# A change to a kernel

A Trainium2 kernel in raw Bass. Each change is traced through the code before it is run; then its result is given, and at the end why.

## The inputs

The reference program's inputs, by name, type and shape:

~~~text
x: float32 [4, 256, 256]
ctx_1024: float32 [4, 4096, 256]
L0_xattn_Wq1: float32 [256, 512]
L0_xattn_Wk1: float32 [256, 512]
L0_xattn_Wv1: float32 [256, 512]
L0_xattn_Wk2: float32 [256, 512]
L0_xattn_Wv2: float32 [256, 512]
L0_xattn_Wo: float32 [512, 256]
L0_xattn_bo: float32 [256]
L0_attn_ln_w: float32 [256]
L0_attn_ln_b: float32 [256]
L0_attn_r_w1: float32 [256, 128]
L0_attn_r_b1: float32 [128]
L0_attn_r_w2: float32 [128, 1]
L0_attn_r_b2: float32 [1]
L0_attn_Wq: float32 [256, 256]
L0_attn_bq: float32 [256]
L0_attn_Wk: float32 [256, 256]
L0_attn_bk: float32 [256]
L0_attn_Wv: float32 [256, 256]
L0_attn_bv: float32 [256]
L0_attn_Wo: float32 [256, 256]
L0_attn_bo: float32 [256]
L0_attn_in_w: float32 [256, 1024]
L0_attn_conv_w: float32 [512, 4]
L0_attn_conv_b: float32 [512]
L0_attn_xproj_w: float32 [512, 48]
L0_attn_dt_w: float32 [16, 512]
L0_attn_dt_b: float32 [512]
L0_attn_A_log: float32 [512, 16]
L0_attn_Dp: float32 [512]
L0_attn_out_w: float32 [512, 256]
L0_ffn_router_w: float32 [8, 256]
L0_ffn_w_gate: float32 [8, 512, 256]
L0_ffn_w_up: float32 [8, 512, 256]
L0_ffn_w_down: float32 [8, 256, 512]
~~~

## The kernel

This version passes the check below. Parts that the changes do not touch are left out, as marked.

~~~python
from contextlib import ExitStack
import numpy as np
import concourse.bass as bass
from concourse import mybir
F32 = mybir.dt.float32
F32R = mybir.dt.float32r
ALU = mybir.AluOpType
ACT = mybir.ActivationFunctionType
AX_X = mybir.AxisListType.X
P = 128
B, N1, D = 4, 256, 256
N2 = 4096
DC = D // P
QT = N1 // P
TT = B * QT
# ... lines 16 to 23 left out
TOP = N1 // 4
NS = N1 - TOP
HC = P // AHD
RH = D // 2
DIN = 2 * D
CT = DIN // P
DS, DCONV = 16, 4
# ... lines 31 to 53 left out
class Norm:
# ... lines 55 to 68 left out
    def normalize(self, dve, calls, x, out):
        n, done = self.n, self.done
        at = calls * self.per_call
# ... lines 72 to 77 left out
        dve.tensor_scalar(self.var[:, :], self.agg[:, :, 1], EPS, None, ALU.add).then_inc(done, 1)
# ... lines 79 to 89 left out
        for t in range(n):
            dve.tensor_scalar(out[:, t, :], x[:, t, :], self.agg[:, t, 0:1], self.rstd[:, t:t + 1],
                              ALU.subtract, ALU.mult).then_inc(done, 1)
# ... lines 93 to 97 left out
def cross_attention(nc, x, ctxT, w, X1, ident, psum):
    wq, wk1, wk2, wv1, wv2, wo, bo = (w[n] for n in ("Wq1", "Wk1", "Wk2", "Wv1", "Wv2", "Wo", "bo"))
    ctx, sems = ExitStack(), []
    with ctx:
        def sb(name, shape, dt=F32):
            return ctx.enter_context(nc.sbuf_tensor(name, shape, dt))
        def sem(name):
            sems.append(ctx.enter_context(nc.semaphore(name)))
            return sems[-1]
        ones = sb("xa_ones", [P, P], F32R)
        ctx_hi = sb("xa_ctx_hi", [P, DC, N2], F32R)
        with nc.sbuf_tensor("xa_ctx_in", [P, DC, N2], F32) as ctx_in:
            pass
        ctx_lo = sb("xa_ctx_lo", [P, DC, N2], F32R)
        with nc.sbuf_tensor("xa_xl_T", [P, DC, B * N1], F32) as xl_T:
# ... lines 113 to 123 left out
        with nc.sbuf_tensor("xa_xl", [P, TT, D], F32) as xl:
# ... lines 125 to 175 left out
        out_projected = sem("xa_out_projected")
        x1_done = sem("xa_x1_done")
        S, M, KQ, O = psum[:, 0:4, :], psum[:, 4:6, :], psum[:, 6, :], psum[:, 7, :]
# ... lines 179 to 212 left out
        def _(sp):
            sp.dma_start(X1[:, :, :], x.rearrange("b (t p) d -> p (b t) d", p=P)).then_inc(x_loaded, 16)
            sp.dma_start(bo_sb, bo.rearrange("(a d) -> a d", a=1).broadcast_to([P, D])).then_inc(x_loaded, 16)
# ... lines 216 to 253 left out
        def _(pool):
# ... lines 255 to 260 left out
            def split_chunk(b, c):
                at = slice(c * KG, (c + 1) * KG)
                pool.wait_ge(ctx_hi_done, b * CHUNKS + c + 1)
                pool.tensor_tensor(ctx_lo[:, :, at], ctx_in[:, :, at],
                                   ctx_hi[:, :, at].bitcast(F32), ALU.subtract).then_inc(ctx_split, 1)
            def split_weights(v):
                pool.wait_ge(w_hi_done, v + 1)
                pool.tensor_tensor(w_lo[:, :, :, :].rearrange("p k c n -> p (k c n)"), w_raw,
                                   w_hi[:, :, :, :].rearrange("p k c n -> p (k c n)").bitcast(F32),
                                   ALU.subtract).then_inc(w_split, 1)
            def split_values_weights(c):
                pool.wait_ge(wv_hi_done, c + 1)
                pool.tensor_tensor(wv_lo[:, :, :, :].rearrange("p k c n -> p (k c n)"), wv_raw,
                                   wv_hi[:, :, :, :].rearrange("p k c n -> p (k c n)").bitcast(F32),
                                   ALU.subtract).then_inc(wv_split, 1)
# ... lines 276 to 281 left out
            for t in range(TT):
                pool.tensor_tensor(X1[:, t, :], X1[:, t, :], bo_sb, ALU.add).then_inc(bias_added, 1)
# ... lines 284 to 293 left out
        def _(act):
            def split_weights(v):
# ... lines 296 to 298 left out
                nc.scalar.activation(w_hi[:, :, :, :].rearrange("p k c n -> p (k c n)"), w_raw,
                                     ACT.Copy).then_inc(w_hi_done, 1)
            def split_values_weights(c):
# ... lines 302 to 304 left out
                nc.scalar.activation(wv_hi[:, :, :, :].rearrange("p k c n -> p (k c n)"), wv_raw,
                                     ACT.Copy).then_inc(wv_hi_done, 1)
            def split_chunk(b, c):
                at = slice(c * KG, (c + 1) * KG)
                act.wait_ge(ctx_loaded[c], b * 16 + 16)
                nc.scalar.activation(ctx_hi[:, :, at], ctx_in[:, :, at], ACT.Copy).then_inc(ctx_hi_done, 1)
            def store_q_hi(v):
                act.wait_ge(q_projected, v + 1)
                nc.scalar.activation(q_hi[:, v % 2, :], q_bank(v)[:, 0:N1], ACT.Copy).then_inc(q_hi_done, 1)
# ... lines 314 to 319 left out
            def store_values(c, j):
# ... lines 321 to 323 left out
                nc.scalar.activation(vals[:, 2 * j:2 * j + 2, :],
                                     v_bank(c, j).rearrange("p (t e) -> p t e", t=2), ACT.Copy).then_inc(v_stored, 1)
# ... lines 326 to 347 left out
            for u, d in steps():
# ... lines 349 to 363 left out
                if d == 4 and u % PAIRS == 2 and u + 2 < U:
                    b = u // PAIRS + 1
                    act.wait_ge(k_projected, (u + 1) * NG + 1)
                    nc.scalar.activation(own_hi[:, :, :], xl_T[:, :, b * N1:(b + 1) * N1],
                                         ACT.Copy).then_inc(own_hi_done, 1)
# ... lines 369 to 371 left out
        def _(dve):
# ... lines 373 to 378 left out
            def split_own(b):
                latents = slice(b * N1, (b + 1) * N1)
                dve.wait_ge(own_hi_done, b + 1)
                dve.tensor_tensor(own_lo[:, :, latents], xl_T[:, :, latents], own_hi[:, :, :].bitcast(F32),
                                  ALU.subtract).then_inc(own_split, 1)
            def split_q(v):
                dve.wait_ge(q_hi_done, v + 1)
                dve.tensor_tensor(q_lo[:, v % 2, :], q_bank(v)[:, 0:N1], q_hi[:, v % 2, :].bitcast(F32),
                                  ALU.subtract).then_inc(q_split, 1)
# ... lines 388 to 395 left out
            def reduce_max(v, g, qt):
                dve.wait_ge(max_scored, (v * NG + g) * QT + qt + 1)
                dve.tensor_reduce(maxes[:, qt, :, g:g + 1], max_banks(v, g, qt)[:, :, 0:group_keys(g)[1]], AX_X,
                                  ALU.max).then_inc(max_reduced, 1)
            def reduce_rows(v):
                dve.wait_ge(max_reduced, (v + 1) * NG * QT)
# ... lines 402 to 405 left out
            def add_probs(u, j):
                n = u * HG + j
                dve.wait_ge(exp_done, n + 1)
                if j == 1:
                    if u > 0:
                        dve.wait_ge(sums_ready, u)
                    dve.tensor_tensor(prob_sum[:, :], probs[:, (n - 1) % RING, :], probs[:, n % RING, :],
                                      ALU.add).then_inc(summed, 1)
                else:
                    dve.wait_ge(summed, sums_done(n) - 1)
                    dve.tensor_tensor(prob_sum[:, :], prob_sum[:, :], probs[:, n % RING, :],
                                      ALU.add).then_inc(summed, 1)
# ... lines 418 to 420 left out
            def normalize(u):
# ... lines 422 to 425 left out
                if b > 0 and p == 0:
                    dve.wait_ge(out_projected, b)
                dve.tensor_tensor(heads_T[:, p, :], O[:, 0:N1], inv_sum[:, :], ALU.mult).then_inc(o_normalized, 1)
            def add_output(b):
                dve.wait_ge(out_projected, b + 1)
                dve.tensor_tensor(X1[:, b * QT:(b + 1) * QT, :], KQ.rearrange("p (t d) -> p t d", t=QT),
                                  X1[:, b * QT:(b + 1) * QT, :], ALU.add).then_inc(x1_done, 1)
# ... lines 433 to 484 left out
        def _(pe):
# ... lines 486 to 612 left out
            def project_output(b):
# ... lines 614 to 620 left out
                i.then_inc(out_projected, 1)
# ... lines 622 to 633 left out
            for u, d in steps():
                v = u + 1
                following = v < U
                if following and d == 0:
                    project_queries(v)
                    project_keys(v, 0, v * NG * QT, values)
# ... lines 640 to 643 left out
                if following:
                    score_for_max(v, d, 0, values)
                    maxima = (v * NG + d) * QT + 1
# ... lines 647 to 664 left out
            project_output(B - 1)
# ... lines 666 to 670 left out
def mixer(nc, w, X1, ident, psum):
    ctx = ExitStack()
    with ctx:
        def sb(name, shape, dt=F32):
            return ctx.enter_context(nc.sbuf_tensor(f"mx_{name}", shape, dt))
        def sem(name):
            return ctx.enter_context(nc.semaphore(f"mx_{name}"))
        NT = B * NS
        HT = NT // 2
        TH, HB, NH = TT // 2, B // 2, B * N1 // 2
        RINGS, DECAYS, LEAD = 5, 2, 2
        OWN = [s for s in range(DS) if s % 3 == 2]
        LOW = 64
        VD = AHD + 1
        def take(area, at, *dims):
            n = 1
            for d in dims:
                n *= d
# ... lines 689 to 694 stand in the diff
        th = take(rows_area, 0, CT, NT)
        z = take(rows_area, 2048, 2, NH)
        inner = take(rows_area, 3072, 2, NH)
        score = take(rows_area, 4096, B * N1)
        ties = take(rows_area, 5120, TT, N1)
        xn = take(rows_area, 7168, TT, D)
        xn_T = take(rows_area, 9216, DC, B * N1)
        zt = take(rows_area, 11264, 2, 2 * NS)
        c_area = sb("c_area", [P, len(OWN) * NT])
        c_rows = take(c_area, 0, len(OWN), NT)
        e = take(c_area, 0, 2, AH, TOP)
        o = take(c_area, 2048, 2, AH, AHD)
        o_T = take(c_area, 2560, 2, DC, P)
        drive_area = sb("drive", [P, RINGS * NT])
        drive = [take(drive_area, i * NT, NT) for i in range(RINGS)]
        in_w = take(drive_area, 0, DC, 2 * DIN)
        wq = take(drive_area, 2048, DC, D)
        wk = take(drive_area, 2560, DC, D)
        wv = take(drive_area, 3072, DC, D)
        xc = sb("xc", [P, CT, NT])
# ... lines 715 to 721 stand in the diff
        delta = sb("delta", [P, CT, NT])
        proj = sb("proj", [RANK, NT])
        parts = sb("parts", [P, NT], F32R)
        pick = sb("pick", [P, RANK], F32R)
        lnw = sb("lnw", [P, D])
        lnb = sb("lnb", [P, D])
        rw1 = sb("rw1", [P, DC, RH])
        rb1 = sb("rb1", [P, 1])
        rb1_root = sb("rb1_root", [P, 1])
        rw2 = sb("rw2", [P, 1])
        rb2 = sb("rb2", [P, 1])
        wo = sb("wo", [P, DC, D])
        bq = sb("bq", [P, DC])
        bk = sb("bk", [P, DC])
        bv = sb("bv", [1, D])
        bo = sb("bo", [P, D])
        conv_w = sb("conv_w", [P, CT, DCONV])
        conv_b = sb("conv_b", [P, CT])
        xproj_w = sb("xproj_w", [P, CT, RANK])
        dt_w = sb("dt_w", [DTR, DIN])
        dt_b = sb("dt_b", [P, CT])
        a_log = sb("a_log", [P, CT, DS])
        a_neg = sb("a_neg", [P, CT, DS])
        skip = sb("skip", [P, CT])
        out_w = sb("out_w", [P, CT, D])
# ... lines 747 to 765 left out
        before = sb("before", [P, P])
        earlier = sb("earlier", [P, QT, N1])
        columns = sb("columns", [P, N1])
        q_T = sb("q_T", [P, DC, B, TOP])
        k_T = sb("k_T", [P, DC, B, TOP])
        head_mask = sb("head_mask", [P, HC])
        k_heads = [sb(f"k_heads{i}", [P, DC, HC, TOP]) for i in range(2)]
        v2 = sb("v2", [P, B, AH // 2, 2, VD])
# ... lines 774 to 776 left out
        banks = [psum[:, i, :] for i in range(8)]
# ... lines 778 to 868 left out
        attended = sem("attended")
        zeroed = sem("zeroed")
        c_spread = sem("c_spread")
        decay_done = sem("decay_done")
        drive_done = sem("drive_done")
        scanned = sem("scanned")
        read_out_v = sem("read_out_v")
        read_out_p = sem("read_out_p")
        summed = sem("summed")
# ... lines 878 to 884 stand in the diff
        GROUPS = ((0, 1), (1, 4), (4, 8), (8, 16))
        def pool_reads(n):
            return n // DS * len(OWN) + sum(s < n % DS for s in OWN)
        def half(b):
            return slice((b % 2) * TOP, (b % 2 + 1) * TOP)
        def rest(b):
            return slice((1 - b % 2) * TOP, (2 - b % 2) * TOP)
        block = ctx.enter_context(nc.Block())
        @block.sync
        def _(sp):
# ... lines 895 to 917 left out
            sp.dma_start(out_w[:, :, :], w["out_w"].rearrange("(c p) k -> p c k", p=P)).then_inc(ss_loaded, 16)
# ... lines 919 to 931 left out
            sp.wait_ge(z_done, 2 * CT)
            load_b(3)
            sp.wait_ge(attended, B)
            for k, s in enumerate(OWN):
                sp.dma_start(c_rows[:, k, :], scratch[DS + s:DS + s + 1, :].broadcast_to([P, NT])
                             ).then_inc(c_loaded[k], 16)
        @block.gpsimd
        def _(pool):
# ... lines 940 to 950 left out
            pool.affine_select(out=earlier[:, :, :], in_=earlier[:, :, :], compare_op=ALU.is_gt, fill=0.0,
                               base=0, pattern=[[P, QT], [-1, N1]], channel_multiplier=1).then_inc(masked, 1)
# ... lines 953 to 964 left out
            for b in range(B):
                if b >= 2:
                    pool.wait_ge(a_scored, b - 1)
                for c in range(DC):
                    pool.tensor_tensor(k_heads[b % 2][:, c, :, :],
                                       k_T[:, c, b, :].unsqueeze(1).broadcast_to([P, HC, TOP]),
                                       head_mask[:, :].unsqueeze(2).broadcast_to([P, HC, TOP]),
                                       ALU.mult).then_inc(k_heads_done, 1)
            for ct in range(CT):
                pool.wait_ge(delta_done, ct + 1)
                pool.tensor_tensor(dx[:, ct, :], delta[:, ct, :], xc[:, ct, :], ALU.mult).then_inc(dx_done, 1)
                if ct == 0:
                    pool.wait_ge(z_done, 2 * CT)
                    pool.wait_ge(dx_done, 1)
                    for n in range(LEAD):
                        pool.wait_ge(b_loaded[n], 16)
                        pool.tensor_tensor(drive[n][:, :], dx[:, 0, :], b_rows[:, n, :], ALU.mult).then_inc(drive_done, 1)
            pool.wait_ge(dx_done, CT)
            def make_drive(n):
                ct, s = n // DS, n % DS
# ... lines 985 to 988 left out
                pool.tensor_tensor(drive[n % RINGS][:, :], dx[:, ct, :], b_rows[:, s, :], ALU.mult).then_inc(drive_done, 1)
            for n in range(CT * DS):
                s = n % DS
                if n + LEAD < CT * DS:
                    make_drive(n + LEAD)
                if s in OWN:
                    if n < DS:
                        pool.wait_ge(c_loaded[OWN.index(s)], 16)
# ... lines 997 to 1002 stand in the diff
            nc.scalar.activation(root_var[:, :, :], var[:, :, :], ACT.Sqrt).then_inc(root_done, 1)
            def store_xn_T(t):
                act.wait_ge(xn_transposed, t + 1)
                nc.scalar.activation(xn_T[:, :, t * P:(t + 1) * P],
                                     banks[t][:, 0:DC * P].rearrange("p (c q) -> p c q", c=DC),
                                     ACT.Copy).then_inc(xn_T_stored, 1)
            def store_z(h):
                act.wait_ge(hidden, h + 1)
# ... lines 1011 to 1019 left out
            def add_normed(t):
                act.wait_ge(gain_ready, 2)
                act.wait_ge(scaled, t + 1)
                nc.scalar.activation(X1[:, t, :], X1[:, t, :], ACT.Identity, bias=shift[:, t:t + 1],
# ... lines 1024 to 1034 left out
            def store_perm_T(b):
                act.wait_ge(perm_transposed, b + 1)
                nc.scalar.activation(perm_T[:, b, :, :], banks[(2, 3, 6, 7)[b]][:, :].rearrange(
                    "p (a t) -> p a t", a=2), ACT.Copy).then_inc(perm_T_stored, 1)
            def store_xi(n):
                ct, h = n // 2, n % 2
                act.wait_ge(inner_projected, n + 1)
                nc.scalar.activation(xi[:, ct, HB * h:HB * (h + 1), DCONV - 1:],
                                     banks[n % 2][:, 0:HT].rearrange("p (b t) -> p b t", b=HB),
                                     ACT.Copy).then_inc(xi_stored, 1)
            def conv_tanhs(ct):
                act.wait_ge(conv_done, ct + 1)
                nc.scalar.activation(th[:, ct, :], xc[:, ct, :], ACT.Tanh).then_inc(conv_tanh, 1)
            def store_qk(c):
                act.wait_ge(qkv_loaded, 16 * QKV)
                act.wait_ge(qk_projected, 2 * c + 1)
                nc.scalar.activation(q_T[:, c, :, :], banks[4 + 2 * c][:, 0:B * TOP].rearrange("p (b q) -> p b q", b=B),
                                     ACT.Identity, bias=bq[:, c:c + 1]).then_inc(qk_stored, 1)
                act.wait_ge(qk_projected, 2 * c + 2)
                nc.scalar.activation(k_T[:, c, :, :], banks[5 + 2 * c][:, 0:B * TOP].rearrange("p (b q) -> p b q", b=B),
                                     ACT.Identity, bias=bk[:, c:c + 1]).then_inc(qk_stored, 1)
            def store_v(b):
                act.wait_ge(values_ready, 2)
                act.wait_ge(v_projected, b + 1)
                for h in range(2):
                    at = slice(h * TOP, (h + 1) * TOP)
                    nc.scalar.activation(v2[at, b, :, h, 0:AHD], banks[2 + b % 2][at, 0:D].rearrange(
                        "p (a h e) -> p a h e", a=AH // 2, h=2)[:, :, h, :], ACT.Copy).then_inc(v_stored, 1)
# ... lines 1063 to 1089 left out
            for h in range(2):
                nc.scalar.activation(proj[:, h * HT:(h + 1) * HT], banks[h][0:RANK, 0:HT],
                                     ACT.Copy).then_inc(proj_stored, 1)
# ... lines 1093 to 1106 left out
            def store_probs_T(i):
                for n in range(2):
                    act.wait_ge(probs_transposed, 2 * i + n + 1)
                    nc.scalar.activation(probs_T[:, i, 4 * n:4 * n + 4, :],
                                         banks[6 + n][:, :].rearrange("p (a q) -> p a q", a=4),
                                         ACT.Copy).then_inc(probs_T_stored, 1)
            def store_o_T(i):
                act.wait_ge(o_transposed, i + 1)
                nc.scalar.activation(o_T[:, i, :, :], banks[7][:, 0:DC * P].rearrange(
                    "p (c q) -> p c q", c=DC), ACT.Copy).then_inc(o_T_stored, 1)
# ... lines 1117 to 1134 left out
            nc.scalar.activation(parts[0:RANK, :], proj[:, :], ACT.Copy).then_inc(proj_hi_done, 1)
# ... lines 1136 to 1138 left out
            for ct in range(CT):
                ln_steps(ct)
            store_o_T(1)
            act.wait_ge(a_ready, 1)
            act.wait_ge(delta_done, 1)
            act.wait_ge(zeroed, 1)
            for n in range(CT * DS):
                ct, s = n // DS, n % DS
                if s == 0 and ct > 0:
                    act.wait_ge(delta_done, ct + 1)
                if n >= DECAYS:
                    act.wait_ge(scanned, n - DECAYS + 1)
# ... lines 1151 to 1156 stand in the diff
                dve.wait_ge(scaled, t + 1)
                dve.scalar_tensor_tensor(xn[:, t, :], xs[:, t, :], rstd[:, 1, t:t + 1], lnb[:, :],
                                         ALU.mult, ALU.add).then_inc(xn_ready, 1)
            for t in range(TT):
                dve.bn_stats(stats[:, t, :], X1[:, t, :]).then_inc(normed, 1)
            dve.wait_ge(normed, TT)
            for t in range(TT):
                dve.bn_aggr(agg[:, t, :], stats[:, t, :]).then_inc(normed, 1)
            dve.wait_ge(normed, 2 * TT)
            dve.tensor_scalar(var[:, 0, :], agg[:, :, 1], EPS, None, ALU.add).then_inc(normed, 1)
            dve.tensor_scalar(var[:, 1, :], agg[:, :, 1], 1.0 + EPS, EPS * EPS, ALU.mult, ALU.add).then_inc(normed, 1)
            dve.wait_ge(route_loaded, 16 * ROUTE)
            dve.wait_ge(consts, 6)
            for h in range(2):
                dve.memset(v2[h * TOP:(h + 1) * TOP, :, :, h, AHD:VD], 1.0).then_inc(values_ready, 1)
            dve.tensor_scalar(rw2_bc[:, :], ones[:, :], rw2[:, 0:1], None, ALU.mult).then_inc(rw2_ready, 1)
            dve.tensor_scalar(rb1_root[:, :], rb1[:, :], CUBIC ** 0.5, None, ALU.mult).then_inc(bias_scaled, 1)
            for t in range(TT):
                dve.scalar_tensor_tensor(xs[:, t, :], X1[:, t, :], agg[:, t, 0:1], lnw[:, :],
                                         ALU.subtract, ALU.mult).then_inc(scaled, 1)
                if t == TH - 1:
# ... lines 1178 to 1185 left out
                    dve.scalar_tensor_tensor(rstd[:, :, :], factor[:, :, :], 1.5, guess[:, :, :], ALU.add,
# ... lines 1187 to 1192 left out
            dve.tensor_scalar(gain[:, :], rstd[:, 0, :], 1.0, None, ALU.add).then_inc(gain_ready, 1)
            dve.scalar_tensor_tensor(shift[:, :], agg[:, :, 0], -1.0, rstd[:, 0, :], ALU.mult,
                                     ALU.mult).then_inc(gain_ready, 1)
            def gelu_inner(h):
                dve.wait_ge(z_squared, h + 1)
                dve.wait_ge(z_stored, h + 1)
                dve.scalar_tensor_tensor(inner[:, h, :], inner[:, h, :], 1.0, z[:, h, :], ALU.add,
                                         ALU.mult).then_inc(gelu_in, 1)
            def gelu_outer(h):
                dve.wait_ge(tanh_done, h + 1)
                dve.scalar_tensor_tensor(z[:, h, :], inner[:, h, :], 1.0, z[:, h, :], ALU.add,
                                         ALU.mult).then_inc(gelu_done, 1)
            def store_scores(h):
                dve.wait_ge(scored, h + 1)
                dve.tensor_scalar(score[:, h * NH:(h + 1) * NH], banks[TH * h + 1][:, :], 0.5, rb2[:, 0:1],
                                  ALU.mult, ALU.add).then_inc(score_stored, 1)
            def rank_tokens(h):
# ... lines 1210 to 1217 left out
                for t in tiles:
                    all_scores = score[:, (t // QT) * N1:(t // QT + 1) * N1]
                    dve.scalar_tensor_tensor(ties[:, t, :], all_scores, score_col[:, t:t + 1],
                                             earlier[:, t % QT, :], ALU.is_equal, ALU.mult).then_inc(ties_done, 1)
                for t in tiles:
                    all_scores = score[:, (t // QT) * N1:(t // QT + 1) * N1]
                    dve.wait_ge(ties_done, t + 1)
                    dve.scalar_tensor_tensor(ties[:, t, :], all_scores, score_col[:, t:t + 1],
                                             ties[:, t, :], ALU.is_gt, ALU.add).then_inc(above_done, 1)
                dve.wait_ge(above_done, TH * (h + 1))
                dve.tensor_reduce(rank[:, at], ties[:, at, :], AX_X, ALU.add).then_inc(rank_done, 1)
                dve.wait_ge(rank_done, h + 1)
                dve.tensor_scalar(other[:, at], rank[:, at], float(TOP), None, ALU.is_ge).then_inc(other_done, 1)
                dve.tensor_scalar(base[:, at], rank[:, at], float(NS), None, ALU.add).then_inc(base_done, 1)
            def place_tokens(h):
# ... lines 1233 to 1236 left out
                dve.tensor_tensor(diff[:, at].rearrange("p (b t) -> p t b", t=QT),
                                  banks[TH * h + 3][:, 0:TH].rearrange("p (t b) -> p t b", t=QT),
                                  base[:, at].rearrange("p (b t) -> p t b", t=QT), ALU.subtract).then_inc(place_step, 1)
# ... lines 1240 to 1242 left out
                dve.tensor_tensor(place[:, at], diff2[:, at], base[:, at], ALU.add).then_inc(placed, 1)
# ... lines 1244 to 1269 left out
            def convolve(ct):
                dve.wait_ge(xi_stored, 2 * ct + 2)
                out = xc[:, ct, :].rearrange("p (b t) -> p b t", b=B)
                dve.tensor_scalar(out, xi[:, ct, :, 0:NS], conv_w[:, ct, 0:1], conv_b[:, ct:ct + 1],
                                  ALU.mult, ALU.add).then_inc(conv_step, 1)
                for j in range(1, DCONV):
                    dve.wait_ge(conv_step, (DCONV - 1) * ct + j)
                    dve.scalar_tensor_tensor(out, xi[:, ct, :, j:j + NS], conv_w[:, ct, j:j + 1], out,
                                             ALU.mult, ALU.add).then_inc(
# ... lines 1279 to 1284 left out
            dve.wait_ge(perm_transposed, B)
# ... lines 1286 to 1304 left out
            def gate(m):
                dve.wait_ge(z_tanh, m + 1)
                dve.scalar_tensor_tensor(
# ... lines 1308 to 1310 left out
                    ALU.add, ALU.mult).then_inc(z_done, 1)
# ... lines 1312 to 1315 left out
            def finish_steps(ct):
                dve.wait_ge(dt_ln, ct + 1)
                dve.scalar_tensor_tensor(delta[:, ct, :], delta[:, ct, :], 0.0, dx[:, ct, :],
                                         ALU.max, ALU.add).then_inc(delta_done, 1)
# ... lines 1320 to 1326 left out
            def add_attended(i):
                dve.wait_ge(a_out, i + 1)
                dve.wait_ge(out_loaded, 32)
                if i == 0:
                    dve.wait_ge(z_projected, 2 * CT)
                for b in range(2 * i, 2 * i + 2):
                    dve.tensor_tensor(mixed[half(b), b, 1, :], banks[7][half(b), 0:D], bo[half(b), :],
                                      ALU.add).then_inc(attended, 1)
# ... lines 1335 to 1351 left out
            dve.tensor_tensor(parts[LOW:LOW + RANK, :], proj[:, :], parts[0:RANK, :].bitcast(F32),
                              ALU.subtract).then_inc(proj_split, 1)
# ... lines 1354 to 1361 left out
            dve.wait_ge(attended, B)
            for i in range(DECAYS):
                last = dve.memset(decay[i].rearrange("p (b t) -> p b t", b=B)[:, :, 0:1], 0.0)
            last.then_inc(zeroed, 1)
            def finish(ct):
                dve.wait_ge(summed, DS * (ct + 1))
                for h in range(2):
                    at = slice(h * HT, (h + 1) * HT)
                    dve.scalar_tensor_tensor(xc[:, ct, at], xc[:, ct, at], skip[:, ct:ct + 1],
                                             banks[h][:, 0:HT], ALU.mult, ALU.add).then_inc(skipped, 1)
                dve.wait_ge(skipped, 2 * ct + 2)
                dve.scalar_tensor_tensor(xc[:, ct, :], xc[:, ct, :], 0.5,
                                         z_gate[:, ct, :, :].rearrange("p b t -> p (b t)"),
                                         ALU.mult, ALU.mult).then_inc(gated, 1)
            for n in range(CT * DS):
                ct, s = n // DS, n % DS
                dve.wait_ge(decay_done, n + 1)
                dve.wait_ge(drive_done, n + 1)
                dve.tensor_tensor_scan(drive[n % RINGS][:, :], decay[n % DECAYS], drive[n % RINGS][:, :], 0.0,
                                       ALU.mult, ALU.add).then_inc(scanned, 1)
                if s == 1 and ct > 0:
                    finish(ct - 1)
                if s in OWN:
                    continue
                dve.wait_ge(scanned, n + 1)
                dve.wait_ge(c_spread, n + 1 - pool_reads(n))
# ... lines 1388 to 1401 stand in the diff
                pe.wait_ge(xn_ready, t + 1)
                for c in range(DC):
                    i = pe.transpose(banks[t][:, c * P:(c + 1) * P], xn[:, t, c * P:(c + 1) * P], ident[:, :])
                i.then_inc(xn_transposed, 1)
            def project_hidden(h):
                pe.wait_ge(xn_T_stored, TH * (h + 1))
                for c in range(DC):
                    i = pe.matmul(banks[TH * h][:, :], rw1[:, c, :], xn_T[:, c, h * NH:(h + 1) * NH],
                                  start=(c == 0), stop=(c == DC - 1))
# ... lines 1411 to 1420 left out
            def count_others(h):
                bank = banks[TH * h + 3]
                pe.wait_ge(other_done, h + 1)
                o3 = other[:, TH * h:TH * (h + 1)].rearrange("p (b t) -> p b t", t=QT)
# ... lines 1425 to 1427 left out
            def permute(b):
                bank = banks[(0, 1, 4, 5)[b]]
                pe.wait_ge(perm_done, QT * (b + 1))
                for c in range(DC):
                    for t in range(QT):
                        i = pe.matmul(bank[:, c * N1:(c + 1) * N1], xn[:, QT * b + t, c * P:(c + 1) * P],
                                      perm[:, QT * b + t, :], start=(t == 0), stop=(t == QT - 1))
                i.then_inc(permuted, 1)
            def turn_permutation(b):
                bank = banks[(2, 3, 6, 7)[b]]
                pe.wait_ge(placed, b // HB + 1)
                for t in range(QT):
                    square = perm[:, QT * b + t, :]
                    pe.transpose(bank[:, t * P:(t + 1) * P], square[:, 0:P], ident[:, :])
                    at = slice(N1 + t * P, N1 + (t + 1) * P)
                    if b % 2 == 1:
                        i = pe.transpose(bank[:, at], square[:, P:N1], ident[:, :])
                    else:
                        pe.matmul(bank[rest(b), at], square[:, P:NS], ident[:, :], start=True, stop=True)
                        i = pe.matmul(bank[half(b), at], square[:, NS:N1], ident[:, :], start=True, stop=True)
# ... lines 1448 to 1515 left out
            def score_heads(b):
                first = 2 if b < 2 else 0
                pe.wait_ge(k_heads_done, DC * (b + 1))
                if b < 2:
                    pe.wait_ge(v_stored, 2 * B)
                else:
                    pe.wait_ge(dt_biased, 2 * CT)
# ... lines 1523 to 1527 left out
            def turn_probs(i):
                pe.wait_ge(exp_done, i + 1)
                flat = e[:, i, :, :].rearrange("p h k -> p (h k)")
                for n in range(2):
                    if i == 1:
                        pe.wait_ge((o_stored, attended)[n], (1, 2)[n])
# ... lines 1534 to 1565 left out
            for n in range(1, 2 * CT):
                project_inputs(n)
            pe.wait_ge(qkv_loaded, 16 * QKV)
            pe.wait_ge(perm_T_stored, B)
# ... lines 1570 to 1572 left out
            pe.wait_ge(xi_stored, 2 * CT)
# ... lines 1574 to 1602 left out
            turn_probs(1)
            weigh_values(1)
            turn_heads(1)
            project_attended(1)
            pe.wait_ge(pick_ready, 2)
            pe.wait_ge(proj_split, 1)
            def spread_row(s):
                r = DTR + DS + s
                for h in range(2):
# ... lines 1612 to 1620 stand in the diff
                    pe.wait_ge(read_out_v, n - pool_reads(n) + 1)
                    following = n + 2 if (n + 1) % DS in OWN else n + 1
                    if following < CT * DS:
                        spread_row(following % DS)
                if s == 0 and ct >= 1:
                    pe.wait_ge(skipped, 2 * ct)
                for h in range(2):
# ... lines 1628 to 1654 stand in the diff
        def sb(name, shape, dt=F32):
            return ctx.enter_context(nc.sbuf_tensor(f"ex_{name}", shape, dt))
        def sem(name):
            return ctx.enter_context(nc.semaphore(f"ex_{name}"))
        NTOK = B * N1
        HALF = NTOK // 2
        router = sb("router", [P, DC, E])
        raw = sb("raw", [P, 3, DC, HID])
        w_hi = [sb(f"w_hi{i}", [P, 3, DC, HID], F32R) for i in range(2)]
        w_lo = [sb(f"w_lo{i}", [P, 3, DC, HID], F32R) for i in range(2)]
        less = sb("less", [P, E, E])
        xf = sb("xf", [P, TT, D])
# ... lines 1667 to 1672 left out
        same = sb("same", [P, TT, E, E])
# ... lines 1674 to 1679 left out
        gated = sb("gated", [P, 2, HALF])
# ... lines 1681 to 1708 left out
        added = sem("added")
# ... lines 1710 to 1715 left out
        def _(sp):
# ... lines 1717 to 1733 left out
            for half in range(2):
                tiles = slice(half * TH, (half + 1) * TH)
                sp.wait_ge(added, (E - 1) * TT + (half + 1) * TH + OPEN)
                sp.dma_start(y[:, tiles, :], X1[:, tiles, :]).then_inc(stored, 16)
            sp.wait_ge(stored, 32)
        @block.gpsimd
        def _(pool):
# ... lines 1741 to 1744 left out
            def up_low(i, e):
                pool.wait_ge(up_hi_done, e + 1)
                pool.tensor_tensor(w_lo[i][:, 0:2, :, :], raw[:, 0:2, :, :], w_hi[i][:, 0:2, :, :].bitcast(F32),
                                   ALU.subtract).then_inc(up_split, 1)
            def down_low(i, e):
                pool.wait_ge(down_hi_done, e + 1)
                pool.tensor_tensor(w_lo[i][:, 2, :, :], raw[:, 2, :, :], w_hi[i][:, 2, :, :].bitcast(F32),
                                   ALU.subtract).then_inc(down_split, 1)
            def low_parts(e, half):
                pool.wait_ge(down_done[half], e * TH + OPEN)
                for c in range(HC2):
# ... lines 1756 to 1758 left out
                    pool.tensor_tensor(h_lo[:, c, at], hidden[:, n % 2, :], h_hi[:, c, at].bitcast(F32),
                                       ALU.subtract).then_inc(h_split, 1)
# ... lines 1761 to 1777 left out
        def _(act):
            act.wait_ge(up_loaded, 32)
            nc.scalar.activation(w_hi[0][:, 0:2, :, :], raw[:, 0:2, :, :], ACT.Copy).then_inc(up_hi_done, 1)
            act.wait_ge(down_loaded, 16)
            nc.scalar.activation(w_hi[0][:, 2, :, :], raw[:, 2, :, :], ACT.Copy).then_inc(down_hi_done, 1)
            norm.root(act, 0)
            for t in range(TT):
                act.wait_ge(transposed, t + 1)
                nc.scalar.activation(xf_T[:, :, t * P:(t + 1) * P],
                                     banks[t][:, 0:DC * P].rearrange("p (c q) -> p c q", c=DC),
                                     ACT.Copy).then_inc(xf_T_stored, 1)
            act.wait_ge(up_loaded, 64)
            nc.scalar.activation(w_hi[1][:, 0:2, :, :], raw[:, 0:2, :, :], ACT.Copy).then_inc(up_hi_done, 1)
            act.wait_ge(step, 2)
            nc.scalar.activation(p[:, :, :], logits[:, :, :], ACT.Exp).then_inc(p_exp, 1)
            def up_high(i, e):
                act.wait_ge(up_loaded, e * 32 + 32)
                nc.scalar.activation(w_hi[i][:, 0:2, :, :], raw[:, 0:2, :, :], ACT.Copy).then_inc(up_hi_done, 1)
            def down_high(i, e):
                act.wait_ge(down_loaded, e * 16 + 16)
                nc.scalar.activation(w_hi[i][:, 2, :, :], raw[:, 2, :, :], ACT.Copy).then_inc(down_hi_done, 1)
            def expert(e, k, up_next, down_next):
                for n in range(GU):
# ... lines 1801 to 1809 left out
                    nc.scalar.activation(h_hi[:, c, at], hidden[:, n % 2, :], ACT.Copy).then_inc(h_hi_done, 1)
# ... lines 1811 to 1821 left out
        def _(dve):
            dve.sem_inc(added, OPEN)
# ... lines 1824 to 1826 left out
            for t in range(TT):
# ... lines 1828 to 1831 left out
                dve.tensor_tensor(x_lo[:, :, at], xf_T[:, :, at], x_hi[:, :, at].bitcast(F32),
                                  ALU.subtract).then_inc(x_split, 1)
# ... lines 1834 to 1837 left out
            dve.tensor_tensor(logits[:, :, :], scores, top[:, :].unsqueeze(2).broadcast_to([P, TT, E]),
                              ALU.subtract).then_inc(step, 1)
# ... lines 1840 to 1849 left out
            dve.tensor_tensor(above[:, :, :, :], above[:, :, :, :], same[:, :, :, :], ALU.add).then_inc(step, 1)
            dve.wait_ge(step, 6)
            dve.tensor_reduce(rank[:, :, :], above[:, :, :, :], AX_X, ALU.add).then_inc(step, 1)
# ... lines 1853 to 1857 left out
            dve.tensor_reduce(csum[:, :], chosen[:, :, :], AX_X, ALU.add).then_inc(step, 1)
# ... lines 1859 to 1865 left out
            def pieces(e, half):
                for c in range(HC2):
# ... lines 1868 to 1870 left out
                    dve.scalar_tensor_tensor(gated[:, n % 2, :], tanh[:, n % 2, :], 1.0, banks[b][:, :],
                                             ALU.add, ALU.mult).then_inc(gated_done, 1)
# ... lines 1873 to 1876 left out
            def add(e, half):
                for t in range(half * TT // 2, (half + 1) * TT // 2):
                    dve.wait_ge(down_done[half], e * TH + t % TH + 1 + OPEN)
                    dve.scalar_tensor_tensor(X1[:, t, :], banks[4 + t % 4][:, 0:D],
                                             combine[:, t, bass.ds(e, 1)], X1[:, t, :],
                                             ALU.mult, ALU.add).then_inc(added, 1)
# ... lines 1883 to 1892 left out
        def _(pe):
# ... lines 1894 to 1922 left out
            def down(k, e, half):
                for t in range(half * TT // 2, (half + 1) * TT // 2):
                    if t == half * TT // 2:
                        pe.wait_ge(h_split, e * GU + (half + 1) * HC2 + BUFFERS)
                    if t >= 4:
                        pe.wait_ge(added, e * TT + t - 3 + OPEN)
                    elif t == 0:
                        pe.wait_ge(added, e * TT + OPEN)
# ... lines 1931 to 1955 left out
def program(nc, x, ctxT, xattn, attn, ffn, out):
    ctx = ExitStack()
    with ctx:
        X1 = ctx.enter_context(nc.sbuf_tensor("X1", [P, TT, D], F32))
        ident = ctx.enter_context(nc.sbuf_tensor("ident", [P, P], F32))
        psum = ctx.enter_context(nc.psum_tensor("psum", [P, 8, 512], F32))
        banks = [psum[:, i, :] for i in range(8)]
# ... lines 1963 to 1993 left out
~~~

## The check

Each version is built for the chip and then run in the instruction-level simulator with its race detector on. The run must end, and the outputs must be finite and agree with the reference within bounds. A version can fail by a data race, a semaphore race, a deadlock, NaN or inf, wrong values, a read of memory that it has not written, or a refusal by the build. The simulator fills memory that was never written with NaN and refuses most reads of bytes that still belong to an earlier tile.

## Change 1, to the kernel above

~~~diff
--- before.py
+++ after.py
@@ -689,6 +689,10 @@
             names = "abcd"[:len(dims)]
             return area[:, at:at + n].rearrange(f"p ({' '.join(names)}) -> p {' '.join(names)}",
                                                 **dict(zip(names, dims)))
+        OUT = ((4, 5, 6, 7), (2, 3, 0, 1))
+        with nc.sbuf_tensor("mx_mixed_parts", [P, 2, B, 2, D], F32R) as mixed_parts:
+            pass
+        mixed_hi, mixed_lo = mixed_parts[:, 0], mixed_parts[:, 1]
         rows_area = sb("rows", [P, DS * NT])
         b_rows = take(rows_area, 0, DS, NT)
         xs = take(rows_area, 0, TT, D)
@@ -715,7 +719,7 @@
         perm = take(xc[:, :, :].rearrange("p c n -> p (c n)"), 0, TT, N1)
         mixed = sb("mixed", [P, B, 2, D])
         xp = take(mixed[:, :, :, :].rearrange("p b a d -> p (b a d)"), 0, DC, B, N1)
-        perm_T = sb("perm_T", [P, B, 2, N1])
+        perm_T = sb("perm_T", [P, B, 2, N1], F32R)
         xi = sb("xi", [P, CT, B, NS + DCONV - 1])
         dx = take(xi[:, :, :, :].rearrange("p c b t -> p (c b t)"), 0, CT, NT)
         z_gate = sb("z_gate", [P, CT, B, NS])
@@ -878,7 +882,10 @@
         skipped = sem("skipped")
         gated = sem("gated")
         out_projected = sem("out_projected")
-        mixed_done = sem("mixed_done")
+        attended_hi_done = sem("attended_hi_done")
+        attended_split = sem("attended_split")
+        mixed_hi_done = sem("mixed_hi_done")
+        mixed_split = sem("mixed_split")
         scattered = sem("scattered")
         added = sem("added")
         ROUTE, QKV, SSM = 6, 6, 6
@@ -997,6 +1004,9 @@
                     pool.wait_ge(scanned, n + 1)
                     pool.tensor_tensor(drive[n % RINGS][:, :], drive[n % RINGS][:, :], c_rows[:, OWN.index(s), :],
                                        ALU.mult).then_inc(read_out_p, 1)
+            pool.wait_ge(attended_hi_done, 1)
+            pool.tensor_tensor(mixed_lo[:, :, 1, :], mixed[:, :, 1, :], mixed_hi[:, :, 1, :].bitcast(F32),
+                               ALU.subtract).then_inc(attended_split, 1)
         @block.scalar
         def _(act):
             act.wait_ge(normed, 2 * TT + 2)
@@ -1151,6 +1161,16 @@
                 nc.scalar.activation(decay[n % DECAYS].rearrange("p (b t) -> p b t", b=B)[:, :, 1:NS],
                                      delta[:, ct, :].rearrange("p (b t) -> p b t", b=B)[:, :, 1:NS], ACT.Exp,
                                      scale=a_neg[:, ct, s:s + 1]).then_inc(decay_done, 1)
+            act.wait_ge(attended, B)
+            act.wait_ge(drive_done, CT * DS)
+            nc.scalar.activation(mixed_hi[:, :, 1, :], mixed[:, :, 1, :], ACT.Copy).then_inc(attended_hi_done, 1)
+            act.wait_ge(attended_split, 1)
+            for b in range(B):
+                act.wait_ge(out_projected, b + 1)
+                for a in range(2):
+                    m = slice(0, P) if a == 0 else rest(b)
+                    nc.scalar.activation(mixed_hi[m, b, a, :], banks[OUT[a][b]][m, 0:D],
+                                         ACT.Copy).then_inc(mixed_hi_done, 1)
         @block.vector
         def _(dve):
             def normalize_tile(t):
@@ -1388,14 +1408,23 @@
                 h = drive[n % RINGS][:, :].rearrange("p (a t) -> p a t", a=2)
                 dve.tensor_tensor(h, h, c_row, ALU.mult).then_inc(read_out_v, 1)
             finish(CT - 1)
+            dve.wait_ge(attended_split, 1)
+            def split(b, a):
+                m = slice(0, P) if a == 0 else rest(b)
+                dve.wait_ge(mixed_hi_done, 2 * b + a + 1)
+                dve.tensor_tensor(mixed_lo[m, b, a, :], banks[OUT[a][b]][m, 0:D],
+                                  mixed_hi[m, b, a, :].bitcast(F32), ALU.subtract).then_inc(mixed_split, 1)
+            def add(b):
+                for t in range(QT * b, QT * (b + 1)):
+                    dve.wait_ge(scattered, t + 1)
+                    dve.tensor_tensor(X1[:, t, :], X1[:, t, :], banks[OUT[t % QT][b]][:, 0:D], ALU.add).then_inc(added, 1)
             for b in range(B):
-                dve.wait_ge(out_projected, 2 * b + 1)
-                dve.tensor_copy(mixed[:, b, 0, :], banks[4 + 2 * (b % 2)][:, 0:D]).then_inc(mixed_done, 1)
-                dve.wait_ge(out_projected, 2 * b + 2)
-                dve.tensor_copy(mixed[rest(b), b, 1, :], banks[5 + 2 * (b % 2)][rest(b), 0:D]).then_inc(mixed_done, 1)
-            for t in range(TT):
-                dve.wait_ge(scattered, t + 1)
-                dve.tensor_tensor(X1[:, t, :], X1[:, t, :], banks[t % 4][:, 0:D], ALU.add).then_inc(added, 1)
+                for a in range(2):
+                    split(b, a)
+                if b >= 2:
+                    add(b - 2)
+            add(B - 2)
+            add(B - 1)
         @block.tensor
         def _(pe):
             def turn_tile(t):
@@ -1612,9 +1641,42 @@
                     i = pe.matmul(banks[2 + h][:, 0:HT], pick[:, r:r + 1].broadcast_to([P, P]),
                                   parts[:, h * HT:(h + 1) * HT], start=True, stop=True)
                 i.then_inc(c_spread, 1)
+            def project(b, a, cts):
+                m = slice(0, P) if a == 0 else rest(b)
+                n = P if a == 0 else NS - P
+                for ct in cts:
+                    i = pe.matmul(banks[OUT[a][b]][m, 0:D],
+                                  xc[:, ct, b * NS + a * P:b * NS + a * P + n], out_w[:, ct, :],
+                                  start=(ct == 0), stop=(ct == CT - 1))
+                return i
+            def project_most(b, a):
+                pe.wait_ge(gated, CT - 1)
+                if a == 0:
+                    pe.wait_ge(scanned, CT * DS - 1 if b < 2 else CT * DS)
+                elif b < 2:
+                    pe.wait_ge(read_out_v, CT * DS - pool_reads(CT * DS))
+                else:
+                    pe.wait_ge(skipped, 2 * CT)
+                project(b, a, range(CT - 1))
+            def project_last(b):
+                pe.wait_ge(gated, CT)
+                for a in range(2):
+                    i = project(b, a, range(CT - 1, CT))
+                i.then_inc(out_projected, 1)
+            def scatter(b):
+                pe.wait_ge(attended_split, 1)
+                pe.wait_ge(mixed_split, 2 * b + 2)
+                for t in range(QT * b, QT * (b + 1)):
+                    for k, part in enumerate((mixed_hi, mixed_lo)):
+                        for a in range(2):
+                            i = pe.matmul(banks[OUT[t % QT][b]][:, 0:D], perm_T[:, b, a, (t % QT) * P:(t % QT + 1) * P],
+                                          part[:, b, a, :], start=(k == 0 and a == 0), stop=(k == 1 and a == 1))
+                    i.then_inc(scattered, 1)
             spread_row(0)
             for n in range(CT * DS):
                 ct, s = n // DS, n % DS
+                if n == CT * DS - 1:
+                    project_most(0, 0)
                 if s in OWN:
                     pe.wait_ge(read_out_p, pool_reads(n + 1))
                 else:
@@ -1628,27 +1690,19 @@
                     i = pe.matmul(banks[h][:, 0:HT], ident[:, :], drive[n % RINGS][:, h * HT:(h + 1) * HT],
                                   start=(s == 0), stop=(s == DS - 1))
                 i.then_inc(summed, 1)
-            pe.wait_ge(gated, CT)
-            for b in range(B):
-                for a in range(2):
-                    if b >= 2:
-                        pe.wait_ge(mixed_done, 2 * (b - 2) + a + 1)
-                    m = slice(0, P) if a == 0 else rest(b)
-                    n = P if a == 0 else NS - P
-                    for ct in range(CT):
-                        i = pe.matmul(banks[4 + 2 * (b % 2) + a][m, 0:D],
-                                      xc[:, ct, b * NS + a * P:b * NS + a * P + n], out_w[:, ct, :],
-                                      start=(ct == 0), stop=(ct == CT - 1))
-                    i.then_inc(out_projected, 1)
-            for t in range(TT):
-                b = t // QT
-                pe.wait_ge(mixed_done, 2 * b + 2)
-                if t >= 4:
-                    pe.wait_ge(added, t - 3)
-                for a in range(2):
-                    i = pe.matmul(banks[t % 4][:, 0:D], perm_T[:, b, a, (t % QT) * P:(t % QT + 1) * P],
-                                  mixed[:, b, a, :], start=(a == 0), stop=(a == 1))
-                i.then_inc(scattered, 1)
+            for b, a in ((0, 1), (1, 0), (1, 1), (2, 0)):
+                project_most(b, a)
+            project_last(0)
+            project_most(3, 0)
+            project_last(1)
+            project_most(2, 1)
+            scatter(0)
+            project_last(2)
+            project_most(3, 1)
+            scatter(1)
+            project_last(3)
+            scatter(2)
+            scatter(3)
 def experts(nc, w, X1, out, ident, banks):
     ctx = ExitStack()
     with ctx:
~~~

### Trace

1. The hunks in order.
- Names: `OUT = ((4,5,6,7),(2,3,0,1))`. `mixed_parts` [128, 2, 4, 2, 256] F32R is opened and closed just before `rows_area`.
- `perm_T` becomes F32R.
- Semaphores: `mixed_done` goes; `attended_hi_done`, `attended_split`, `mixed_hi_done`, `mixed_split` come.
- Pool: after its loop, one subtract into `mixed_lo[:, :, 1, :]`.
- ACT: after the decays, a copy of the attended rows, then 8 copies from PSUM into `mixed_hi`.
- DVE: `split` and `add` replace the copies and the old add loop.
- PE: `project`, `project_most`, `project_last` and `scatter`; one `project_most(0, 0)` inside the last trip; the old projection and scatter loops go.

2. Space and aliasing. `mixed_parts` takes 2·4·2·256·4 = 16384 bytes, released before `rows_area` (16·768·4 = 49152 bytes) takes the place, so the peak does not grow. `mixed_hi` is floats 0..2047 of the rows and `mixed_lo` is 2048..4095. Together they cover `b_rows` rows 0 to 5 and the older `xs`, `th`, `z` and `inner`. Does a late `b_rows` read meet the new writes? Row 5 is last read for n = 53. ACT writes `mixed_hi` only after `act.wait_ge(drive_done, CT * DS)`, that is 64, which every drive multiply must have met (2 in the prologue, 62 by `make_drive`). Loads of these rows precede the multiplies that use them. `score`, `ties` and `xn` start at 4096 or later. Closed by that wait.

3. Bytes of `mixed`. ACT copies `mixed[:, :, 1, :]` on all 128 partitions, while `attended` wrote only `half(b)`. Are the `rest(b)` bytes unwritten now that the old copies are gone? `xp = take(mixed..., 0, DC, B, N1)` covers 2·4·256 = 2048 floats, all of `mixed`. `permute` forms all 256 columns for both c, and the projections read `xp`, so the bytes hold finite old activations. The store of `xp` is in lines left out, but PE consumes it before `z_projected`, and DVE waits `z_projected` 2·CT before the first attended add. ACT's `attended` B wait therefore orders it. The stale part is copied and later overwritten.

4. Overwrite order for a = 1. ACT writes all of `mixed_hi[:, :, 1, :]` and increments `attended_hi_done`. Pool waits 1, subtracts, and increments `attended_split`. ACT waits `attended_split` before writing `mixed_hi[rest(b), b, 1]`, and DVE waits it before writing `mixed_lo[rest(b), b, 1]`. Can Pool's wait close a cycle? ACT needs `drive_done` 64, which Pool gives at its n = 61 trip, before this wait. No cycle. All four new semaphores have one producing engine each.

5. Operands. Pool reads and writes SBUF only. The DVE `split` has one PSUM input and one SBUF input on the same partitions, `rest(0)` = 64..127 and `rest(1)` = 0..63. The Trainium skill's PSUM page allows one PSUM tensor input to VectorE, and that holds. Each scatter matmul pairs F32R `perm_T` with F32R parts, 256 columns in one bank. ACT wrote `perm_T` under its new dtype, and its values are 0 or 1. The hi and lo parts are both written as F32R. `mixed_parts[:, 0]` drops one dimension and leaves [128, 4, 2, 256], the shape that the later indices use. No other printed read of `perm_T` exists; the lines left out do not show more.

6. `project_most(0, 0)` at n = 63. It waits `gated` 3, given by `finish(2)` at n = 49, so `xc[:, 0..2]` is final; `finish(3)` writes only `xc[:, 3]`. It waits `scanned` 63. Does that starve DVE? Scan n = 62 needs drive and decay 63, both independent of this PE trip. The C row for n = 63 was spread at PE's n = 61, since 62 % 16 = 14 is in `OWN` and `following = n + 2`. PE's n = 62 trip waited `read_out_p` 20, which already needs scan 62. No cycle. Bank 4's last users are the decay and the scan of n = 62 (`decay[0]` lies in banks 4 and 5), so `scanned` 63 orders them.

7. Other `project_most` calls. (0,1) and (1,1) use banks 2 and 3, where DVE reads C rows. The wait is `read_out_v` 64−20 = 44, and DVE makes exactly 44 non-`OWN` read-outs. (1,0) uses bank 5 after `scanned` 63; (2,0) and (3,0) use 6 and 7 after 64. (2,1) and (3,1) use 0 and 1, which `finish(3)` reads; the wait is `skipped` 8 = 2·4, met only after both halves of the last `ct`. Closed.

8. Accumulation groups. The Trainium skill's PSUM page says that a `first_mm` clears the whole bank over the written quadrants. Group (b, a) stays open between `project_most` and `project_last`. Each of the eight pairs has its own bank, and every scatter into a bank follows that bank's `project_last`. PE order is most (0,1),(1,0),(1,1),(2,0); last 0; most (3,0); last 1; most (2,1); scatter 0; last 2; most (3,1); scatter 1; last 3; scatters 2 and 3. No bank gets a second start with an open sum. The continuing matmul is ct = 3 with start false and stop true.

9. `project_last` increments `out_projected` once, on the a = 1 matmul. The skill's TensorE page says that matmuls complete in program order, so the a = 0 result is complete too. ACT waits b + 1 and gives `mixed_hi_done` 2b + a + 1, and DVE waits exactly that. At (0,0) ACT reads bank 4, and DVE reads it after increment 1; ACT is then on bank 2. Different banks, so no collision.

10. Scatter by hand. b = 0 waits `mixed_split` 2 and writes bank 4 for t = 0 and bank 2 for t = 1. Both splits of b = 0, and through them both ACT reads, are over. b = 1: split 4, banks 5, 3. b = 3: split 8, banks 7, 1. `scattered` rises once per t, to 8, and `add` waits t + 1 on the same bank. The four matmuls sum hi and lo over a = 0, 1, with start on the first and stop on the last. The dropped `added` wait guarded reuse of four banks; now each output has its own bank, and nothing rewrites it in this block.

11. Does the DVE/PE exchange lock? DVE runs splits 0, 1, 2, add 0, split 3, adds 1, 2, 3. PE's scatter 0 needs split 2 (count), free after last 0. Last 2 follows, letting split(2) run. Scatter 1 needs count 4, already possible. Last 3 follows, and add 0 has `scattered` 2 from scatter 0. Split 3 then gives 8, and scatters 2 and 3 finish. No cycle.

12. Removed order: did `gated` 4 also guard `out_w`? Its load counts in `ss_loaded`, with the projection weights used much earlier. The actual wait is in lines left out, but the scan cannot reach `gated` 3 without that group of parameters. `perm_T` is covered by `pe.wait_ge(perm_T_stored, B)`.

13. Weighing. No fault was found. The riskiest new access is ACT's write of `mixed_hi` over `b_rows`, closed by `act.wait_ge(drive_done, CT * DS)`. Next is the reuse of banks 0 to 3, closed by `read_out_v` 44 and `skipped` 8. What remains are unseen uses of `perm_T` and the hidden parameter wait. The forecast is a pass.

Verdict before the run: it passes the check (chance of passing: 87 in 100).

### Result

The version passed the check. It also gave the right result on a Trainium2 chip.

## Why change 1 passed

A near version failed with a data race:

~~~text
RaceCondition: Serialization hazard (Pool instruction with Q7 core 4 reading SBUF partitions 64-79 then Pool instruction with Q7 core 0 reading SBUF partitions 64-79): the earlier instruction is Pool instruction #184 and engine Pool is only synchronized with Pool instructions through #183 when the current instruction issues; two Q7 cores both reading, or both writing, the same 16 SBUF partitions at the same time can corrupt data and hang the Pool engine (seen on trn2 hardware). Make the Pool engine wait for the earlier instruction's completion before it issues the current one.
Earlier instruction:
[cut]
~~~

From that version to this one (the hunks that bear on the fault; 6 others are left out):

~~~diff
--- before.py
+++ after.py
@@ -1004,9 +1005,7 @@
                     pool.tensor_tensor(drive[n % RINGS][:, :], drive[n % RINGS][:, :], c_rows[:, OWN.index(s), :],
                                        ALU.mult).then_inc(read_out_p, 1)
-            for h in range(2):
-                m = slice(h * TOP, (h + 1) * TOP)
-                pool.wait_ge(attended_hi_done, h + 1)
-                pool.tensor_tensor(mixed_lo[m, h::2, 1, :], mixed[m, h::2, 1, :], mixed_hi[m, h::2, 1, :].bitcast(F32),
-                                   ALU.subtract).then_inc(attended_split, 1)
+            pool.wait_ge(attended_hi_done, 1)
+            pool.tensor_tensor(mixed_lo[:, :, 1, :], mixed[:, :, 1, :], mixed_hi[:, :, 1, :].bitcast(F32),
+                               ALU.subtract).then_inc(attended_split, 1)
         @block.scalar
         def _(act):
@@ -1165,13 +1164,11 @@
             act.wait_ge(attended, B)
             act.wait_ge(drive_done, CT * DS)
-            for h in range(2):
-                m = slice(h * TOP, (h + 1) * TOP)
-                nc.scalar.activation(mixed_hi[m, h::2, 1, :], mixed[m, h::2, 1, :],
-                                     ACT.Copy).then_inc(attended_hi_done, 1)
+            nc.scalar.activation(mixed_hi[:, :, 1, :], mixed[:, :, 1, :], ACT.Copy).then_inc(attended_hi_done, 1)
+            act.wait_ge(attended_split, 1)
             for b in range(B):
                 act.wait_ge(out_projected, b + 1)
                 for a in range(2):
                     m = slice(0, P) if a == 0 else rest(b)
-                    nc.scalar.activation(mixed_hi[m, b, a, :], banks[4 + b][m, a * D:(a + 1) * D],
+                    nc.scalar.activation(mixed_hi[m, b, a, :], banks[OUT[a][b]][m, 0:D],
                                          ACT.Copy).then_inc(mixed_hi_done, 1)
         @block.vector
~~~

The easiest place to break is Pool's new subtract, which follows the last C multiply with only `pool.wait_ge(attended_hi_done, 1)` between them. That wait does not cover the multiply. ACT copies after `act.wait_ge(drive_done, CT * DS)`, and the 64th drive is made at Pool's n = 61 trip, before the read-out of n = 62.

The near version split the subtract by `m = slice(h * TOP, (h + 1) * TOP)`. Its h = 1 operands start at partition 64, so core 0 reads 64-79. The multiply over all 128 partitions has core 4 there. The message names exactly those cores and says Pool is synchronized only through #183 when the later instruction issues, with #184 outstanding. Likely #183 is the last drive multiply, #184 the n = 62 read-out, and the later one the h = 1 subtract. The h = 0 half has 64 partitions and no core 4.

The deciding rule is the message's: two Q7 cores must not both read, or both write, the same 16 partitions unordered. Here `mixed_lo[:, :, 1, :]` and both inputs start at partition 0, so each core keeps the partitions it had in the multiply.

The whole-tile copy also touches `rest(b)` rows. `act.wait_ge(attended_split, 1)` and `dve.wait_ge(attended_split, 1)` keep the later PSUM-sourced values on top.

The trace in hindsight. The forecast was right. Steps 4, 7, 8 and 11 carried it: one-way handshakes, 44 non-`OWN` read-outs, 8 skips, and a separate bank for each of the eight groups. Step 4 followed Pool's subtract only for overwrite order and cycles, and step 5 only for memory legality; neither compared its start partition with the Pool multiply before it, the point on which the near version failed. Step 6 on bank 4's earlier users, step 3 on the consumption of `xp`, step 5 on `perm_T` values and step 12 on `out_w` rested on left-out lines. The simulator pass and the right chip result settle those doubts for this version.

To carry over. When a Pool instruction is added or split by partition halves, compare its operands' start partition with that of the preceding Pool instructions. If the starts differ and partitions overlap, find a wait that covers the earlier instruction's own completion, not just one issued before it.
